# A change to a kernel

A Trainium2 kernel in Tile. Each change is traced through the code before it is run; then its result is given, and at the end why.

## The inputs

From the reference program:

~~~python
kernel_name = 'mk_seq_preln_d4_jaxref_r8_3be235'
~~~

The reference program's inputs, by name, type and shape:

~~~text
L0_attn_x: float32 [2, 1024, 128]
L0_attn_ln_g: float32 [128]
L0_attn_ln_b: float32 [128]
L0_attn_W_in: float32 [128, 512]
L0_attn_conv_w: float32 [256, 4]
L0_attn_conv_b: float32 [256]
L0_attn_W_xp: float32 [256, 40]
L0_attn_W_dt: float32 [8, 256]
L0_attn_b_dt: float32 [256]
L0_attn_A_log: float32 [256, 16]
L0_attn_D_param: float32 [256]
L0_attn_W_out: float32 [256, 128]
L0_attn_res_scale: float32 [1]
L0_ffn_wg: float32 [32, 128]
L0_ffn_w1: float32 [32, 128, 128]
L0_ffn_w2: float32 [32, 128, 128]
L0_ffn_w3: float32 [32, 128, 128]
L0_ffn_sw1: float32 [128, 128]
L0_ffn_sw2: float32 [128, 128]
L0_ffn_sw3: float32 [128, 128]
L1_attn_wq: float32 [128, 128]
L1_attn_w_down: float32 [128, 64]
L1_attn_wk_up: float32 [64, 128]
L1_attn_wv_up: float32 [64, 128]
L1_attn_wo: float32 [128, 128]
L1_ffn_router_w: float32 [128, 8]
L1_ffn_router_b: float32 [8]
L1_ffn_w1: float32 [8, 128, 512]
L1_ffn_b1: float32 [8, 512]
L1_ffn_w2: float32 [8, 512, 128]
L1_ffn_b2: float32 [8, 128]
L1_ffn_ow1: float32 [128, 512]
L1_ffn_ob1: float32 [512]
L1_ffn_ow2: float32 [512, 128]
L1_ffn_ob2: float32 [128]
L2_attn_Wq: float32 [128, 128]
L2_attn_Wk: float32 [128, 128]
L2_attn_Wv: float32 [128, 128]
L2_attn_Wo: float32 [128, 128]
L2_ffn_weight: float32 [128, 128]
L2_ffn_alpha: float32 [1]
L2_ffn_bias: float32 [128]
L3_attn_qkv_w: float32 [128, 384]
L3_attn_qkv_b: float32 [384]
L3_attn_qn_scale: float32 [8]
L3_attn_qn_bias: float32 [8]
L3_attn_kn_scale: float32 [8]
L3_attn_kn_bias: float32 [8]
L3_attn_ttt_gate: float32 [128, 512]
L3_attn_ttt_val: float32 [128, 512]
L3_attn_ttt_proj: float32 [512, 128]
L3_attn_proj_w: float32 [128, 128]
L3_attn_proj_b: float32 [128]
L3_ffn_router_w: float32 [7, 128]
L3_ffn_w_gate: float32 [7, 128, 512]
L3_ffn_w_up: float32 [7, 128, 512]
L3_ffn_w_down: float32 [7, 512, 128]
L3_ffn_sw_gate: float32 [1, 128, 512]
L3_ffn_sw_up: float32 [1, 128, 512]
L3_ffn_sw_down: float32 [1, 512, 128]
~~~

## The kernel

This version passes the check below. Parts that the changes do not touch are left out, as marked.

~~~python
from contextlib import ExitStack
import numpy as np
import concourse.bass as bass
import concourse.tile as tile
from concourse import mybir
from concourse.ap import dram_disjoint_views
F32 = mybir.dt.float32
BF16 = mybir.dt.bfloat16
I32 = mybir.dt.int32
AF = mybir.ActivationFunctionType
ALU = mybir.AluOpType
AX = mybir.AxisListType
# ... lines 13 to 18 left out
B = 2
L = 1024
TPB = L // P
CH = 512
# ... lines 23 to 42 left out
def _constants():
# ... lines 44 to 57 left out
    ang = np.outer(np.arange(L, dtype=np.float32), inv).astype(np.float32)
# ... lines 59 to 70 left out
class Room:
    def __init__(self, ap):
        self.ap, self.at, self.made = ap, 0, {}
    def tile(self, shape, dtype, tag=None, name=None, **kw):
        n = int(np.prod(shape[1:]))
        if tag not in self.made:
            assert self.at + n <= self.ap.shape[1], (tag, self.at, n)
            self.made[tag] = self.at, n
            self.at += n
        at, m = self.made[tag]
        assert m == n, tag
        v = self.ap[0 : shape[0], at : at + n]
        if dtype != F32:
            v = v.bitcast(dtype)
        if len(shape) == 2:
            return v
        names = "abc"[: len(shape) - 1]
        return v.rearrange(f"p ({' '.join(names)}) -> p {' '.join(names)}", **dict(zip(names, shape[1:])))
class Route:
    E, CAP, K, HB = 32, 320, 4, NT // 2
    W = D + 2 * K + 1
    def __init__(self, net, pool, keep, h):
# ... lines 93 to 107 left out
        s = slice(h * self.HB, (h + 1) * self.HB)
        self.nc.vector.tensor_copy(self.xf[:, :, self.W - 1 : self.W], net.tok[:, s].unsqueeze(2))
    def tile(self, tag, *shape):
        return self.pool.tile([P, self.HB, *shape], F32, tag=tag, name=tag)
# ... lines 112 to 123 left out
    def apply(self, x):
# ... lines 125 to 129 left out
        for i in range(self.HB):
            src, out = self.half(x)[:, i, :], self.xf[:, i, 0:D]
            if i % 2:
                nc.vector.tensor_scalar(out, src, mv[:, i, 0:1], r[:, i : i + 1], ALU.subtract, ALU.mult)
            else:
                nc.scalar.activation(out, src, AF.Identity, bias=m[:, i : i + 1], scale=r[:, i : i + 1])
# ... lines 136 to 227 left out
class Net:
# ... lines 229 to 231 left out
    def pool(self, ctx, name, bufs=1, **kw):
        return ctx.enter_context(self.tc.tile_pool(name=name, bufs=bufs, **kw))
    def psum(self, ctx, name, bufs=1):
        return self.pool(ctx, name, bufs, space=PSUM)
# ... lines 236 to 246 left out
    def row(self, pool, src, width, tag):
        t = pool.tile([P, width], F32, tag=tag, name=tag)
        self.nc.sync.dma_start(t, src.partition_broadcast(P))
# ... lines 250 to 259 left out
    def ln_stats(self, x, tiles, g):
        nc = self.nc
        st, mv, rstd = tiles
        s = slice(4 * g, 4 * g + 4)
# ... lines 264 to 269 left out
    def ln_apply(self, x, out, tiles, g):
        nc = self.nc
        st, mv, rstd = tiles
        s = slice(4 * g, 4 * g + 4)
# ... lines 274 to 288 left out
        tiles = self.ln_tiles(pool, tag)
        for g in range(NT // 4):
            self.ln_group(x, out, tiles, g)
    def transpose_tokens(self, src, dst, ps, tag="tp"):
        for g in range(NT // 4):
            t = ps.tile([P, CH], F32, tag=tag, name=tag)
            for j in range(4):
                self.tr(t[:, j * P : (j + 1) * P], src[:, 4 * g + j, :])
            self.evac(dst[:, g * CH : (g + 1) * CH], t)
    def softmax(self, src, out, G, pool):
        nc = self.nc
        mx = pool.tile([P, NT], F32, tag="smx", name="smx")
        nc.vector.tensor_reduce(mx, src, AX.X, ALU.max)
        nc.vector.tensor_tensor(out, src, mx.unsqueeze(2).to_broadcast([P, NT, G]), ALU.subtract)
# ... lines 303 to 355 left out
    def setup(self):
# ... lines 357 to 363 left out
        at = 0
        for n, w in _CONST_COLS[:-2]:
            setattr(self, n, tab[:, at : at + w])
            at += w
# ... lines 368 to 375 left out
        self.dram = self.pool(self.ctx, "dram", space=DRAM)
        self.none = self.dram.tile([3, 4 * L], BF16, name="none", tag="none")
# ... lines 378 to 380 left out
    def rows(self):
        self.xe0 = self.dram.tile([32 * 320, 137], F32, name="xe0", tag="xe0")
        self.oe0 = self.dram.tile([4 * N + 1, D], F32, name="oe0", tag="oe0")
        self.xe1 = self.dram.tile([8 * 160, D], F32, name="xe1", tag="xe1")
        self.oe1 = self.dram.tile([8 * 160 + 1, D], F32, name="oe1", tag="oe1")
        self.xe3 = self.dram.tile([38 * P, 133], F32, name="xe3", tag="xe3")
        self.oe3 = self.dram.tile([2 * N + 1, D], F32, name="oe3", tag="oe3")
# ... lines 388 to 428 left out
    def mamba(self, weights, route=None, ins=None):
# ... lines 430 to 432 left out
        G = L // CH
# ... lines 434 to 449 left out
        lw = keep.tile([P, 2, L], F32, tag="lw", name="lw")
        cd = self.dram.tile([NS, N], F32, name="cd", tag="cd")
        with first as ctx2:
# ... lines 453 to 456 left out
            xnT = pa.tile([P, B, L + 3], F32, tag="xnT", name="xnT")
            up = pa.tile([P, B, L + 3], F32, tag="up", name="up")
# ... lines 459 to 462 left out
            both = [(b, hf) for b in range(B) for hf in range(2)]
            def cols(b, g):
                return slice(b * L + g * CH, b * L + (g + 1) * CH)
# ... lines 466 to 468 left out
            cv = pa.tile([P, B, L], F32, tag="cv", name="cv")
            def moments(g):
                s = slice(4 * g, 4 * g + 4)
# ... lines 472 to 499 left out
            with tc.manual_schedule(engines={mybir.EngineType.PE, mybir.EngineType.Activation}):
# ... lines 501 to 509 left out
                for b in range(B):
# ... lines 511 to 517 left out
                for b in range(B):
# ... lines 519 to 524 left out
                    nc.vector.tensor_scalar(
                        v, up[:, b, 0:L], conv[:, 0:1], vecs[:, 0, 1:2], ALU.mult, ALU.add
                    )
                    for k in range(1, 4):
                        nc.vector.scalar_tensor_tensor(
                            v, up[:, b, k : k + L], conv[:, k : k + 1], v, ALU.mult, ALU.add
# ... lines 531 to 540 left out
                def steps(b, hf):
                    t = ps2.tile([P, L], F32, tag="dt", name="dt")
# ... lines 543 to 549 left out
                    e = es[b, hf] = pa.tile([P, L], F32, tag=f"e{b}{hf}", name="e")
                    nc.scalar.activation(e, t, AF.Abs, bias=bias)
                    nc.vector.tensor_scalar(dt[:, hf, b * L : (b + 1) * L], t, bias, 0.0, ALU.add, ALU.max)
                for b in range(B):
# ... lines 554 to 560 left out
                    nc.scalar.activation(u2[:, 1, b * L : (b + 1) * L], cv[:, b, :], AF.Silu)
# ... lines 562 to 572 left out
                for b in range(B):
# ... lines 574 to 578 left out
                    tok = slice(b * L, (b + 1) * L)
                    nc.sync.dma_start(cd[:, tok], cb[0:NS, tok])
                    t = ps.tile([P, TPB, NS], F32, tag="a", name="bt")
                    for i in range(TPB):
                        o = b * L + i * P
# ... lines 584 to 593 left out
                for b, hf in both:
                    tok = slice(b * L, (b + 1) * L)
# ... lines 596 to 608 left out
        with ExitStack() as ctx2:
# ... lines 610 to 612 left out
            units = [(b, n + m, hf) for b in range(B) for n in range(0, NS, 2) for hf in range(2) for m in range(2)]
            made, carried, tags = {}, {}, {}
            ys = {}
            states = [(b, n) for b in range(B) for n in range(NS)]
            def scale(k, half):
                b, n = states[k]
                if half == 0:
                    c = sc.tile([P, L], F32, tag="c", name="c")
                    nc.sync.dma_start(c, cd[n, b * L : (b + 1) * L].partition_broadcast(P))
# ... lines 622 to 629 left out
            def make(u):
                b, n, hf = units[u]
                dBT, c = tags[b, n]
                dA = sc.tile([P, L], F32, tag="dA", name="dA")
                nc.scalar.activation(dA, dt[:, hf, b * L : (b + 1) * L], AF.Exp, scale=am[:, hf, n : n + 1])
                t = ps_b.tile([P, L], F32, tag="b", name="dBu")
# ... lines 636 to 641 left out
            def carry(u):
                dA, t, c = made.pop(u)
                h = sc.tile([P, L], F32, tag="h", name="h")
                nc.vector.tensor_tensor_scan(h, dA, t, 0.0, ALU.mult, ALU.add)
                hc = sc.tile([P, L], F32, tag="hc", name="hc", bufs=2)
                nc.gpsimd.tensor_tensor(hc, h, c, ALU.mult)
                carried[u] = hc
            def add(u):
                b, n, hf = units[u]
                if n == 0:
                    ys[hf] = ps_y.tile([P, L], F32, tag=f"y{hf}", name=f"y{hf}")
                hc = carried.pop(u)
                for g in range(G):
                    s = slice(g * CH, (g + 1) * CH)
                    self.mm(ys[hf][:, s], self.ident, hc[:, s], start=n == 0, stop=n == NS - 1)
            def close(b, hf):
                tok = slice(b * L, (b + 1) * L)
                yt = sc.tile([P, L], F32, tag="h", name="yt")
# ... lines 660 to 663 left out
            def project(b, g):
                o = ps_b.tile([P, 4, D], F32, tag="b", name="o")
                for i in range(4):
                    for hf in range(2):
                        at = b * L + (4 * g + i) * P
                        self.mm(
                            o[:, i, :], zs[:, hf, at : at + P], w_out[:, hf, :],
                            start=hf == 0, stop=hf == 1,
                        )
                s = slice(b * TPB + 4 * g, b * TPB + 4 * g + 4)
# ... lines 674 to 679 left out
            def ring():
                return ps_b.tile([P, L], F32, tag="b", name="ring")
# ... lines 682 to 703 left out
            with tc.manual_schedule(engines={eng.PE, eng.Activation, eng.Pool}):
# ... lines 705 to 708 left out
                for u in range(len(units)):
# ... lines 710 to 716 left out
                    for f in after.get(u, ()):
# ... lines 718 to 730 left out
    def moe0(self, first, ins, begin_next=None):
# ... lines 732 to 737 left out
        with ExitStack() as ctx:
# ... lines 739 to 755 left out
            def shared(g):
                xfT = (first, second)[g // 2].xfT
                s = slice(g % 2 * CH, (g % 2 + 1) * CH)
# ... lines 759 to 768 left out
                s = slice(4 * g, 4 * g + 4)
                nc.vector.tensor_tensor(x[:, s, :], x[:, s, :], o, ALU.add)
            pairs = {}
            def take(q):
# ... lines 773 to 775 left out
                ta = ps.tile([P, CH], F32, tag="o", name="ta")
                tb = ps.tile([P, CH], F32, tag="o2", name="tb")[:, 0:P]
                for j in range(4):
                    self.tr(ta[:, j * P : (j + 1) * P], xe[:, j, 0:D])
                self.tr(tb, xe[:, 4, 0:D])
                nc.scalar.copy(xeT[:, 0:512], ta)
# ... lines 782 to 786 left out
                dst = wk.tile([P, 5], I32, tag="dst", name="dst", bufs=5)
# ... lines 788 to 796 left out
                nc.vector.tensor_scalar(dst, row, float(4 * N), None, ALU.min)
                pairs[q] = [xeT, w, dst]
            def into(q):
                xeT = pairs[q][0]
                hT = wk.tile([P, 640], F32, tag="hT", name="hT")
                for m in range(2):
                    e = 2 * q + m
                    s = slice(m * CAP, (m + 1) * CAP)
# ... lines 805 to 811 left out
            def out_of(q):
                hT, w, dst = pairs.pop(q)
# ... lines 814 to 827 left out
                for j in range(5):
                    nc.gpsimd.indirect_dma_start(
                        out=outs[5 * q + j],
                        out_offset=bass.IndirectOffsetOnAxis(ap=dst[:, j : j + 1], axis=0),
# ... lines 832 to 870 left out
            for g in range(NCHUNK):
                s = slice(4 * g, 4 * g + 4)
# ... lines 873 to 877 left out
    def attn1_begin(self, ctx, after=None):
        nc, a = self.nc, self.a
        po = self.pool(ctx, "a_one", side="right")
        wo = po.tile([P, D], F32, tag="wo", name="wo")
        nc.sync.dma_start(wo, a["L1_attn_wo"])
        sets = []
        fixed = po.tile([7, 2, P], BF16, tag="fixed", name="fixed")
        if after is not None:
            nc.gpsimd.tensor_copy(fixed[0:1, :, 0:1], after.unsqueeze(1).to_broadcast([1, 2, 1]))
        nc.vector.tensor_copy(fixed[:, 0, :], self.rowq[0:7, :])
        nc.vector.tensor_copy(fixed[:, 1, :], self.rowk[0:7, :])
        for n in range(3):
            s = []
            for k, m in enumerate("qk"):
                t = po.tile([P, 4, L], BF16, tag=f"{m}s{n}", name=f"{m}s")
                nc.sync.dma_start(
                    t[72:79].rearrange("p j (i t) -> p (j i) t", t=P),
                    fixed[:, k : k + 1, :].to_broadcast([7, 4 * TPB, P]),
                )
                s.append(t)
            sets.append(s)
        stacks = self.stacks("a")
        nc.sync.dma_start(self.none.rearrange("r (p n) -> (r p) n", p=16), self.nought)
        wq = po.tile([P, 2, D], F32, tag="wq", name="wq")
        nc.sync.dma_start(wq[:, 0, :], a["L1_attn_wq"])
        wd = po.tile([P, 64], F32, tag="wd", name="wd")
        nc.sync.dma_start(wd, a["L1_attn_w_down"])
        wk = po.tile([64, 2, D], F32, tag="wk", name="wk")
        nc.sync.dma_start(wk[:, 0, :], a["L1_attn_wk_up"])
        wv = po.tile([64, D], F32, tag="wv", name="wv")
        nc.sync.dma_start(wv, a["L1_attn_wv_up"])
        cs = po.tile([P, 2, L], F32, tag="cs", name="cs")
        nc.scalar.dma_start(cs.rearrange("p k l -> p (k l)"), a["consts"][:, TAB : TAB + 2 * L])
        for w in (wq, wk):
            v = w.rearrange("p s (c t) -> p s c t", t=2)
            nc.gpsimd.tensor_copy(v[:, 1, :, 0], v[:, 0, :, 1])
            nc.gpsimd.tensor_copy(v[:, 1, :, 1], v[:, 0, :, 0])
        return wo, sets, stacks, wq, wd, wk, wv, cs
    def attn1(self, ctx, begun, load_next=None):
        nc, tc, x = self.nc, self.tc, self.x
        H, HD = 16, 8
        scale = float(1.0 / np.sqrt(np.float32(HD)))
        wo, sets, stacks, wq, wd, wk, wv, cs = begun
        pv = self.pool(ctx, "a_v", side="right")
# ... lines 922 to 929 stand in the diff
        with ExitStack() as ctx2:
            pl = self.pool(ctx2, "a_l", side="right")
            pt = self.pool(ctx2, "a_t", bufs=2, side="right")
            ps = self.psum(ctx2, "a_ps", bufs=6)
            h = pl.tile([P, NT, D], F32, tag="h", name="h")
            hT = pl.tile([P, N], F32, tag="hT", name="hT")
            latT = pl.tile([64, N], F32, tag="latT", name="latT")
            self.layernorm(x, h, pl, "l")
            self.transpose_tokens(h, hT, ps, "a")
            for g in range(NCHUNK):
                s = slice(g * CH, (g + 1) * CH)
                t = ps.tile([P, CH], F32, tag="a", name="lat")
                self.mm(t[:64, :], wd, hT[:, s])
                self.evac(latT[:, s], t[:64, :])
            for g in range(NCHUNK):
                s = slice(g * CH, (g + 1) * CH)
                l = slice(g % 2 * CH, (g % 2 + 1) * CH)
                for m, (w, src) in enumerate(((wq, hT), (wk, latT))):
                    rot = []
                    for k in range(2):
                        t = ps.tile([P, CH], F32, tag="a", name="qk")
                        self.mm(t, w[:, k, :], src[:, s])
                        r = pt.tile([P, CH], F32, tag=f"r{k}", name="r")
                        nc.vector.tensor_tensor(r, t, cs[:, k, l], ALU.mult)
# ... lines 954 to 961 stand in the diff
                    self.mm(t, latT[:, n * P : (n + 1) * P], wv)
                    nc.scalar.copy(
                        vs[n // TPB][:, n % TPB, :, 0:HD], t.rearrange("p (h c) -> p h c", h=H)
                    )
        pw = self.pool(ctx, "a_w", bufs=2, side="right")
        ps_m = self.psum(ctx, "a_m", bufs=2)
        ps_s = self.psum(ctx, "a_s", bufs=3)
        ps_o = self.psum(ctx, "a_o")
        o = ps_o.tile([P, CH], F32, tag="o", name="o")
        nc.vector.memset(o, 0.0)
        later = []
        placed = set()
        def maxima(u, half):
            qs, ks = sets[u % 3]
            nm = pn.tile([P, 4, 4], F32, tag="nm", name="nm")
            if half:
                nm2 = pn.tile([P, 4, 4, 2], F32, tag="nm2", name="nm2")
            for i in range(4 * half, 4 * half + 4):
                lo, nk = i * P, (i + 1) * P
                for c in range(0, nk, CH):
                    e = min(c + CH, nk)
                    m = min(e, lo)
                    for pr in range(2):
                        s = ps_m.tile([P, 2, CH], F32, tag="m", name="s")
                        for jj in range(2):
                            j = 2 * pr + jj
                            for r, f, l in ((75, c, m), (79, max(c, lo), e)):
                                if l > f:
                                    self.mm(s[:, jj, f - c : l - c], qs[:r, j, lo:nk], ks[:r, j, f:l])
                        js = slice(2 * pr, 2 * pr + 2)
                        if half:
                            nc.vector.tensor_reduce(nm2[:, js, i % 4, c // CH], s[:, :, : e - c], AX.X, ALU.max)
                        else:
                            nc.vector.tensor_reduce(
                                nm[:, js, i % 4], s[:, :, : e - c], AX.X, ALU.max, negate=True
                            )
                        yield 0.2 + 2 * (e - c) / 960
            if half:
                nc.vector.tensor_reduce(nm, nm2, AX.X, ALU.max, negate=True)
            nb = pn.tile([P, 3, 4, 4], BF16, tag="nb", name="nb")
            nr = pn.tile([P, 4, 4], F32, tag="nr", name="nr")
            nc.gpsimd.tensor_copy(nb[:, 0], nm)
# ... lines 1004 to 1006 left out
            def place():
# ... lines 1008 to 1016 left out
                placed.add((u, half))
            later.append([5, place])
        outs = {}
        def attend(u, qc):
            b, g = u // 4, u % 4
            qs, ks = sets[u % 3]
            if (b, qc) not in outs:
                outs[b, qc] = pw.tile([P, 4, CH], F32, tag=f"oS{qc}", name="oS")
            last = 4 * qc + 3
            def values(kb, at, p):
                for j in range(4):
                    self.mm(
                        o[32 * j : 32 * j + HD + 1, at:], vs[b][:, kb, 4 * g + j, :],
                        p[:, j, : CH - at], start=kb == 0, stop=kb == last,
                    )
            waiting = None
            for kb in range(last + 1):
                at = max(0, kb * P - qc * CH)
                w = CH - at
                q0 = qc * CH + at
                d = P if kb >= 4 * qc else 0
                kk = slice(kb * P, (kb + 1) * P)
                p = pw.tile([P, 4, CH], F32, tag="p", name="p", bufs=3)
                for pr in (1, 0):
                    ss = [ps_s.tile([P, CH], F32, tag="s", name="sT") for _ in range(2)]
                    for jj in range(2):
                        j = 2 * pr + jj
                        for r, f, l in ((79, 0, d), (75, d, w)):
                            if l > f:
                                self.mm(ss[jj][:, f:l], ks[:r, j, kk], qs[:r, j, q0 + f : q0 + l])
                    for jj in range(2):
                        nc.scalar.activation(p[:, 2 * pr + jj, :w], ss[jj][:, :w], AF.Exp, scale=scale)
                    yield 0.3 + 2 * w / 1200
                if waiting is not None:
                    values(*waiting)
                waiting = (kb, at, p)
            def end(waiting=waiting, oS=outs[b, qc]):
                values(*waiting)
                nc.scalar.copy(oS[:, g, :], o)
                if pieces:
                    pieces.pop(0)(oS[0:1, g, 0:1])
                if g == 3:
                    self.outputs(oS, wo, b * TPB + 4 * qc, pw, ps_s, later)
            later.append([1, end])
        pieces = []
        if load_next is not None:
            self.loaded, piece = load_next()
            pieces = [lambda after, e=e: piece(e, after) for e in range(8)]
        with tc.manual_schedule(engines={mybir.EngineType.PE}):
            units = [(u, half if u < 7 else 1 - half) for u in range(8) for half in range(2)]
# ... lines 1067 to 1074 stand in the diff
        hi, mid, lo = parts = [pool.tile([P, CH], BF16, tag=f"part{c}", name="part", bufs=4) for c in range(3)]
        r = pool.tile([P, CH], F32, tag="rest", name="rest")
        nc.scalar.copy(hi, v)
# ... lines 1078 to 1098 stand in the diff
            while later and later[0][0] <= 0:
                later.pop(0)[1]()
        while A:
# ... lines 1102 to 1109 stand in the diff
                if c is None:
                    ready[m] = tm + 7.0
                    M.pop(0)
                else:
                    tm += c
            elif can_a:
                if (u, part) not in ga:
                    ga[u, part] = attend(u, part)
                    ta = max(ta, ready[u, part])
                c = next(ga[u, part], None)
                if c is None:
# ... lines 1121 to 1126 stand in the diff
        while later:
            tick()
    def outputs(self, o, wo, n, pw, ps, later):
        steps = [self.project1(o[:, :, i * P : (i + 1) * P], wo, n + i, pw, ps) for i in range(4)]
        for k in range(6):
            for i in range(4):
                if 0 <= k - i < 3:
                    later.append([len(later) + 1, steps[i][k - i]])
    def project1(self, o, wo, n, pw, ps):
        nc, x = self.nc, self.x
        st = {}
        def first():
            t = ps.tile([P, 4, P], F32, tag="s", name="ot")
            for g in range(4):
                self.tr(t[:, g, :], o[:, g, :])
            th = t.rearrange("p g (j c) -> p (g j) c", j=4)
            rs = pw.tile([P, 16], F32, tag="rs", name="rs")
            nc.vector.reciprocal(rs, th[:, :, 8])
            st["os"] = pw.tile([P, 16, 8], F32, tag="os", name="os", bufs=3)
            nc.vector.tensor_tensor(
                st["os"], th[:, :, 0:8], rs.unsqueeze(2).to_broadcast([P, 16, 8]), ALU.mult
            )
        def second():
            t = ps.tile([P, 4, P], F32, tag="s", name="oT")
            self.tr(t[:, 0, :], st["os"].rearrange("p h d -> p (h d)"))
            st["oT"] = pw.tile([P, P], F32, tag="oT", name="oT", bufs=3)
            nc.scalar.copy(st["oT"], t[:, 0, :])
        def third():
            t = ps.tile([P, 4, P], F32, tag="s", name="pr")
            self.mm(t[:, 0, :], st["oT"], wo)
            nc.vector.tensor_tensor(x[:, n, :], x[:, n, :], t[:, 0, :], ALU.add)
        return first, second, third
    def load_moe1(self):
        nc, a = self.nc, self.a
        t = self.big()
        w1 = t[:, 0:4096].rearrange("p (e h) -> p e h", e=8)
        w2 = t[:, 4096:8192].rearrange("p (e c d) -> p e c d", e=8, c=4)
        def piece(e, after=None):
            for k, (w, src) in enumerate((
                (w1[:, e], a["L1_ffn_w1"][e]),
                (w2[:, e], a["L1_ffn_w2"][e].rearrange("(c p) d -> p c d", p=P)),
            )):
                if after is not None:
                    at = 4096 * k + CH * e
                    nc.gpsimd.tensor_copy(t[0:1, at : at + 1], after)
                nc.sync.dma_start(w, src)
# ... lines 1173 to 1270 left out
                for c in range(4):
                    self.mm(oa, hT[:, c, 0:128], w2[:, e, c, :], start=c == 0, stop=c == 3)
                for c in range(4):
                    self.mm(ob, hT[:, c, 128:160], w2[:, e, c, :], start=c == 0, stop=c == 3)
                oe = wk.tile([P, 2, D], F32, tag="oe", name="oe")
                be = b2[:, e * D : (e + 1) * D]
                nc.vector.tensor_tensor(oe[:, 0, :], oa, be, ALU.add)
                nc.vector.tensor_tensor(oe[:32, 1, :], ob, be[:32], ALU.add)
                nc.sync.dma_start(self.oe1[e * CAP : e * CAP + 128, :], oe[:, 0, :])
                nc.sync.dma_start(self.oe1[e * CAP + 128 : (e + 1) * CAP, :], oe[:32, 1, :])
            for i in range(NT):
                gt = wk.tile([P, D], F32, tag="gt", name="gt", bufs=4)
                nc.gpsimd.indirect_dma_start(
                    out=gt,
                    out_offset=None,
                    in_=self.oe1,
                    in_offset=bass.IndirectOffsetOnAxis(ap=idx[:, i : i + 1], axis=0),
                )
                nc.vector.tensor_tensor(x[:, i, :], x[:, i, :], gt, ALU.add)
    def attn2(self):
        nc, a, x, tc = self.nc, self.a, self.x, self.tc
        H, HD, KW = 16, 8, 192
        scale = float(1.0 / HD**0.5)
        with ExitStack() as ctx:
            po = self.pool(ctx, "b_one")
            wT = po.tile([P, 4, D], F32, tag="wT", name="wT")
            maskq = po.tile([P, 3, KW], BF16, tag="maskq", name="maskq")
            nc.vector.tensor_copy(maskq, self.bandq.unsqueeze(1).to_broadcast([P, 3, KW]))
            nc.vector.memset(maskq[:, 0, 0:64], NEG)
            maskk = po.tile([P, 2, KW], BF16, tag="maskk", name="maskk")
            nc.vector.tensor_copy(maskk, self.bandk.unsqueeze(1).to_broadcast([P, 2, KW]))
            vs = [po.tile([P, TPB, H, HD + 1], F32, tag=f"v{b}", name="v") for b in range(B)]
            for t in vs:
                nc.gpsimd.memset(t[:, :, :, HD : HD + 1], 1.0)
            sets = []
            fixed = po.tile([3, P], BF16, tag="fixed", name="fixed")
            nc.vector.tensor_copy(fixed, self.rowk[0:3, :])
            for n in range(3):
                s = [po.tile([P, 4, L], BF16, tag=f"{m}s{n}", name=f"{m}s") for m in "qk"]
                nc.sync.dma_start(
                    s[1][72:75].rearrange("p j (i t) -> p (j i) t", t=P),
                    fixed.unsqueeze(1).to_broadcast([3, 4 * TPB, P]),
# ... lines 1313 to 1320 stand in the diff
                pt = self.pool(ctx2, "b_t", bufs=2)
                ps = self.psum(ctx2, "b_ps", bufs=6)
                raw = pl.tile([P, 4, D], F32, tag="raw", name="raw")
                for k, name in enumerate(("Wq", "Wk", "Wv", "Wo")):
                    nc.sync.dma_start(raw[:, k, :], a["L2_attn_" + name])
                t = ps.tile([P, 4, D], F32, tag="a", name="wtp")
                for k in range(4):
                    self.tr(t[:, k, :], raw[:, k, :])
                nc.vector.tensor_copy(wT, t)
                h = pl.tile([P, NT, D], F32, tag="h", name="h")
                hT = pl.tile([P, N], F32, tag="hT", name="hT")
                self.layernorm(x, h, pl, "l")
                self.transpose_tokens(h, hT, ps, "a")
                for g in range(NCHUNK):
                    s = slice(g * CH, (g + 1) * CH)
                    for k in range(2):
                        t = ps.tile([P, CH], F32, tag="a", name="qk")
                        self.mm(t, wT[:, k, :], hT[:, s])
# ... lines 1339 to 1346 stand in the diff
                        self.mm(t, hT[:, n * P : (n + 1) * P], wT[:, 2, :])
                        nc.scalar.copy(
                            vs[n // TPB][:, n % TPB, :, 0:HD], t.rearrange("p (h c) -> p h c", h=H)
                        )
            pw = self.pool(ctx, "b_w", bufs=2)
            ps_m = self.psum(ctx, "b_m", bufs=2)
            ps_s = self.psum(ctx, "b_s", bufs=3)
            ps_o = self.psum(ctx, "b_o")
            o = ps_o.tile([P, CH], F32, tag="o", name="o")
            nc.vector.memset(o, 0.0)
            later = []
            placed = set()
            def maxima(u, half):
                qs, ks = sets[u % 3]
                nm = pn.tile([P, 4, 4], F32, tag="nm", name="nm")
                for i in (4 * half, 4 * half + 2):
                    for pr in range(2):
                        s = ps_m.tile([P, 2, CH], F32, tag="m", name="s")
                        for jj in range(2):
                            m = maskq[:, 0:2] if i == 0 else maskq[:, 1:3]
                            self.mm(
                                s[:, jj, 0 : 2 * KW], self.eye, m.rearrange("p c w -> p (c w)"), stop=False
                            )
                        for ii in range(2):
                            lo = 0 if i + ii else 64
                            q0 = (i + ii) * P
                            for jj in range(2):
                                j = 2 * pr + jj
                                self.mm(
                                    s[:, jj, ii * KW + lo : (ii + 1) * KW], qs[:72, j, q0 : q0 + P],
                                    ks[:72, j, q0 - 64 + lo : q0 + P], start=False, stop=ii == 1,
                                )
                        nc.vector.tensor_reduce(
                            nm[:, 2 * pr : 2 * pr + 2, i % 4 : i % 4 + 2],
                            s[:, :, 0 : 2 * KW].rearrange("p j (i w) -> p j i w", i=2), AX.X, ALU.max, negate=True,
                        )
                        yield 1.0
                nb = pn.tile([P, 3, 4, 4], BF16, tag="nb", name="nb")
                nr = pn.tile([P, 4, 4], F32, tag="nr", name="nr")
                nc.gpsimd.tensor_copy(nb[:, 0], nm)
                nc.gpsimd.tensor_tensor(nr, nm, nb[:, 0], ALU.subtract)
                nc.gpsimd.tensor_copy(nb[:, 1], nr)
                nc.gpsimd.tensor_tensor(nb[:, 2], nr, nb[:, 1], ALU.subtract)
                def place():
# ... lines 1391 to 1399 left out
                    placed.add((u, half))
                later.append([5, place])
            outs = {}
            def attend(u, _):
                b, g = u // 4, u % 4
                qs, ks = sets[u % 3]
                waiting, before = None, None
                def values(kb, p, before):
                    qc = kb // 4
                    if (b, qc) not in outs:
                        outs[b, qc] = pw.tile([P, 4, CH], F32, tag=f"oS{qc}", name="oS")
                    for k in range(2):
                        c = (kb + k) % 4 * P
                        for j in range(4):
                            self.mm(
                                o[32 * j : 32 * j + HD + 1, c : c + P], vs[b][:, kb + k, 4 * g + j, :],
                                p[:, j, k * KW : k * KW + P], stop=kb + k == 0,
                            )
                        if kb + k:
                            q = p if k else before
                            at = (k ^ 1) * KW + P
                            for j in range(4):
                                self.mm(
                                    o[32 * j : 32 * j + HD + 1, c : c + 64], vs[b][:, kb + k - 1, 4 * g + j, :],
                                    q[:, j, at : at + 64], start=False,
                                )
                    if kb % 4 == 2:
                        oS = outs[b, qc]
                        nc.scalar.copy(oS[:, g, :], o)
                        if g == 3:
                            self.outputs(oS, wT[:, 3, :], b * TPB + 4 * qc, pw, ps_s, later)
                for kb in range(0, TPB, 2):
                    p = pw.tile([P, 4, 2 * KW], F32, tag="p", name="p", bufs=4)
                    w = 2 * KW if kb < TPB - 2 else KW + P
                    for pr in (1, 0):
                        ss = [ps_s.tile([P, CH], F32, tag="s", name="sT") for _ in range(2)]
                        for jj in range(2):
                            self.mm(ss[jj][:, :w], self.eye, maskk.rearrange("p c w -> p (c w)")[:, :w], stop=False)
                        for k in range(2):
                            k0 = (kb + k) * P
                            wk = min(KW, L - k0)
                            for jj in range(2):
                                j = 2 * pr + jj
                                self.mm(
                                    ss[jj][:, k * KW : k * KW + wk], ks[:75, j, k0 : k0 + P],
                                    qs[:75, j, k0 : k0 + wk], start=False, stop=k == 1,
                                )
                        for jj in range(2):
                            nc.scalar.activation(p[:, 2 * pr + jj, :w], ss[jj][:, :w], AF.Exp, scale=scale)
                        yield 1.0
                    if waiting is not None:
                        values(*waiting)
                    waiting = (kb, p, before)
                    before = p
                later.append([1, lambda: values(*waiting)])
# ... lines 1455 to 1461 stand in the diff
        with ExitStack() as ctx:
            po = self.pool(ctx, "t_one")
            ps = self.psum(ctx, "t_ps", bufs=2)
            ps1 = self.psum(ctx, "t_ps1")
            w = po.tile([P, D], F32, tag="w", name="w")
            nc.sync.dma_start(w, a["L2_ffn_weight"])
            alpha = self.row(po, a["L2_ffn_alpha"], 1, "alpha")
            bias = self.row(po, a["L2_ffn_bias"], D, "bias")
            dl = po.tile([P, 2], F32, tag="dl", name="dl")
            nc.vector.tensor_reduce(dl[:, 0:1], w, AX.X, ALU.add, apply_absolute_value=True)
            t = ps1.tile([P, P], F32, tag="s", name="s")
            self.mm(t[:, 0:1], self.ones, dl[:, 0:1])
            nc.vector.tensor_scalar(dl[:, 0:1], t[:, 0:1], 1.0 / (D * D), 0.7, ALU.mult, ALU.mult)
            nc.vector.tensor_scalar_mul(dl[:, 1:2], dl[:, 0:1], -1.0)
            lt = po.tile([P, D], F32, tag="lt", name="lt")
            wt = po.tile([P, D], F32, tag="wt", name="wt")
            nc.vector.tensor_scalar(lt, w, dl[:, 1:2], None, ALU.is_lt)
            nc.vector.scalar_tensor_tensor(wt, w, dl[:, 0:1], lt, ALU.is_gt, ALU.subtract)
            nc.vector.tensor_scalar_mul(wt, wt, alpha)
            wT = po.tile([P, D], F32, tag="wT", name="wT")
            t = ps1.tile([P, P], F32, tag="s", name="wtp")
            self.tr(t, wt)
            nc.vector.tensor_copy(wT, t)
            h = po.tile([P, NT, D], F32, tag="h", name="h")
            hT = po.tile([P, N], F32, tag="hT", name="hT")
            self.layernorm(x, h, po, "l")
            self.transpose_tokens(h, hT, ps)
            for g in range(4):
                s = slice(4 * g, 4 * g + 4)
                nc.gpsimd.tensor_tensor(
                    x[:, s, :], x[:, s, :], bias.unsqueeze(1).to_broadcast([P, 4, D]), ALU.add
                )
                t = ps.tile([P, 4, D], F32, tag="o", name="o")
                for j in range(4):
                    n = 4 * g + j
                    self.mm(t[:, j, :], hT[:, n * P : (n + 1) * P], wT)
                nc.vector.tensor_tensor(x[:, s, :], x[:, s, :], t, ALU.add)
    def newton_schulz(self, accs, grad_scale, pool, ps_a, ps, ps_s):
        nc = self.nc
        ca, cb, cc = 3.4445, -4.775, 2.0315
        W = 512
        R3 = range(3)
        if self.nsc is None:
# ... lines 1505 to 1515 left out
        def steps(am, rm, k):
            pm = [None] * 3
            for i in range(k):
                q, last = [], i == k - 1
                for n in R3:
                    t = ps_a.tile([P, P], F32, tag=f"acc{n}", name="AR")
                    self.mm(t, am[n], rm[n])
                    q.append(small("Q", n))
                    nc.vector.tensor_tensor(q[n], t, da, ALU.add)
                if not last:
                    u = []
                    for n in R3:
                        t = ps.tile([P, P], F32, tag="big", name="U")
                        self.mm(t, am[n], q[n])
                        u.append(small("U", n))
                        nc.scalar.copy(u[n], t)
                    for n in R3:
                        t = ps_a.tile([P, P], F32, tag=f"acc{n}", name="A")
                        self.mm(t, q[n], u[n])
                        am[n], rm[n] = small("A", n), small("R", n)
# ... lines 1536 to 1550 left out
        for n, acc in enumerate(accs):
# ... lines 1552 to 1556 left out
            xs.append(g)
        xts = []
        for n, g in enumerate(xs):
# ... lines 1560 to 1564 left out
            xts.append(xt)
# ... lines 1566 to 1576 left out
        for n in R3:
            t = gram(xts[n], n)
            am.append(small("A", n))
            rm.append(small("R", n))
# ... lines 1581 to 1594 left out
        for n in R3:
            t = gram(xts[n], n)
            am[n], rm[n] = small("A", n), small("R", n)
# ... lines 1598 to 1605 left out
        for n, g in enumerate(xs):
            t = ps.tile([P, W], F32, tag="big", name="x")
            self.mm(t, pm[n], g)
            out.append(t)
        return out
    def ttt(self):
# ... lines 1612 to 1614 left out
        with ExitStack() as ctx:
# ... lines 1616 to 1687 left out
            with ExitStack() as ctx2:
# ... lines 1689 to 1694 left out
                for _ in range(STEPS):
                    acc = [ps_a.tile([P, W], F32, tag=f"acc{n}", name=f"acc{n}") for n in range(3)]
                    for i in range(NT):
                        tk = slice(i * P, (i + 1) * P)
# ... lines 1699 to 1740 left out
                    for th, g in zip((gate, val, pjT), xs):
# ... lines 1742 to 1746 left out
            with ExitStack() as ctx2:
                wk = self.pool(ctx2, "l_o", bufs=2)
                ps = self.psum(ctx2, "l_ops", bufs=2)
                for g in range(NCHUNK):
                    s = slice(g * CH, (g + 1) * CH)
# ... lines 1752 to 1766 left out
                    ts_ = slice(4 * g, 4 * g + 4)
# ... lines 1768 to 1771 left out
    def load_moe3(self):
        nc, a = self.nc, self.a
        v = self.big().rearrange("p (e k h) -> p e k h", e=8, k=3)
        for e in range(8):
            pre, at = ("L3_ffn_w_", e) if e < 7 else ("L3_ffn_sw_", 0)
            nc.sync.dma_start(v[:, e, 0, :], a[pre + "gate"][at])
            nc.sync.dma_start(v[:, e, 1, :], a[pre + "up"][at])
            nc.sync.dma_start(
                v[:, e, 2, :].rearrange("p (c d) -> p c d", c=4),
                a[pre + "down"][at].rearrange("(c p) d -> p c d", p=P),
            )
        return v
    def moe3(self, wts):
        nc, a, x, tc = self.nc, self.a, self.x, self.tc
        E, TL = 7, 38
        with ExitStack() as ctx:
# ... lines 1788 to 1882 left out
            def hidden(g, c):
                if c == 0:
                    shared[g] = wk.tile([P, 4, CH], F32, tag="hT", name="hT")
                s = slice(g * CH, (g + 1) * CH)
                hc = slice(c * P, (c + 1) * P)
# ... lines 1888 to 1893 left out
            def down(g):
# ... lines 1895 to 1902 left out
                s = slice(4 * g, 4 * g + 4)
# ... lines 1904 to 1907 left out
            def take(q):
# ... lines 1909 to 1913 left out
                t = ps.tile([P, CH], F32, tag="tp", name="ta")
# ... lines 1915 to 1921 left out
                dst = wk.tile([P, 4], I32, tag="dst", name="dst", bufs=3)
# ... lines 1923 to 1935 left out
                nc.vector.tensor_scalar(dst[:, :m], row[:, :m], float(2 * N), None, ALU.min)
                groups[q // 4] = xeT, w, dst
            def into(t):
                at = nc.values_load(
                    off[0:1, t : t + 1], engines=[mybir.EngineType.PE], min_val=0, max_val=6 * 1536,
                    skip_runtime_bounds_check_because="it is at most 6 times 1536 by the minimum above",
# ... lines 1942 to 1946 left out
                self.mm(G, tok, flat[:, bass.ds(at, CH)])
                self.mm(U, tok, flat[:, bass.ds(at + CH, CH)])
                nc.scalar.activation(h, G, AF.Silu)
                nc.vector.tensor_tensor(h, h, U, ALU.mult)
                tiles[t] = [at, h]
# ... lines 1952 to 1959 left out
            def out_of(t):
                at, hT = tiles.pop(t)
                _, w, dst = groups[t // 4]
                o = ps.tile([P, 4, D], F32, tag="o", name="oe")[:, 0, :]
                for c in range(4):
                    self.mm(
                        o, hT[:, c * P : (c + 1) * P], flat[:, bass.ds(at + (2 * CH + c * P), P)],
# ... lines 1967 to 1970 left out
                nc.gpsimd.indirect_dma_start(
                    out=outs[t],
                    out_offset=bass.IndirectOffsetOnAxis(ap=dst[:, t % 4 : t % 4 + 1], axis=0),
# ... lines 1974 to 2015 left out
            for g in range(NCHUNK):
                s = slice(4 * g, 4 * g + 4)
# ... lines 2018 to 2068 left out
def kernel(**inputs):
# ... lines 2070 to 2082 left out
    out = nc.dram_tensor("out_0_dram", (B, L, D), F32, kind="ExternalOutput").ap()
# ... lines 2084 to 2087 left out
~~~

## The check

Each version is built for the chip and then run in the instruction-level simulator with its race detector on. The run must end, and the outputs must be finite and agree with the reference within bounds. A version can fail by a data race, a semaphore race, a deadlock, NaN or inf, wrong values, a read of memory that it has not written, or a refusal by the build. The simulator fills memory that was never written with NaN and refuses most reads of bytes that still belong to an earlier tile. Tile gives a tile its slot at its first write; tiles of one tag take their slots in the order in which the code first writes them, while other ready work may be reordered; a deadlock over slots is found when the kernel is built.

## Change 1, to the kernel above

~~~diff
--- before.py
+++ after.py
@@ -922,8 +922,8 @@
         vs = [pv.tile([P, TPB, H, HD + 1], F32, tag=f"v{b}", name="v") for b in range(B)]
         for t in vs:
             nc.gpsimd.memset(t[:, :, :, HD : HD + 1], 1.0)
-        def expand(u):
-            self.expand(u, sets, stacks)
+        def expand(u, only=None):
+            self.expand(u, sets, stacks, only)
             if u >= 3:
                 nc.sync.dma_start(sets[u % 3][0][72:75], self.none.rearrange("p (j l) -> p j l", j=4))
         pn = self.pool(ctx, "a_n", bufs=2, side="right")
@@ -954,8 +954,10 @@
                         rot.append(r)
                     nc.gpsimd.tensor_tensor(rot[0], rot[0], rot[1], ALU.add)
                     self.split3(rot[0], m, g, stacks, pt)
+                if g < 2:
+                    expand(0, g)
                 if g == 1:
-                    for u in range(3):
+                    for u in range(1, 3):
                         expand(u)
                 for n in range(4 * g, 4 * g + 4):
                     t = ps.tile([P, D], F32, tag="a", name="v")
@@ -1067,8 +1069,11 @@
             self.interleave(list(units), list(units), maxima, attend, placed, expand, later)
     def stacks(self, tag):
         return [
-            [self.dram.tile([16 * r, L], BF16, name=f"{tag}{m}{b}", tag=f"{tag}{m}{b}") for m, r in (("q", 24), ("k", 40))]
-            for b in range(B)
+            [
+                [self.dram.tile([16 * r, L // n], BF16, name=f"{tag}{m}{b}{i}", tag=f"{tag}{m}{b}{i}") for i in range(n)]
+                for m, r in (("q", 24), ("k", 40))
+            ]
+            for b, n in ((0, 2), (1, 1))
         ]
     def split3(self, v, keys, g, stacks, pool):
         nc = self.nc
@@ -1078,21 +1083,27 @@
         nc.gpsimd.tensor_tensor(r, v, hi, ALU.subtract)
         nc.scalar.copy(mid, r)
         nc.vector.tensor_tensor(lo, r, mid, ALU.subtract)
-        s = slice(g % 2 * CH, (g % 2 + 1) * CH)
-        t = stacks[g // 2][keys].rearrange("(h c d) n -> c h d n", h=16, d=8)
+        to = stacks[g // 2][keys]
+        s = slice(0, CH) if len(to) > 1 else slice(g % 2 * CH, (g % 2 + 1) * CH)
+        t = to[g % len(to)].rearrange("(h c d) n -> c h d n", h=16, d=8)
         eng = nc.gpsimd if g > 1 else nc.sync
         for c in range(5 if keys else 3):
             eng.dma_start(t[c, :, :, s], parts[c % 3])
-    def expand(self, u, sets, stacks):
-        for dst, src in zip(sets[u % 3], stacks[u // 4]):
-            v = src.rearrange("(h r) n -> r h n", h=16)[:, 4 * (u % 4) : 4 * (u % 4) + 4, :]
-            for s in range(3):
-                at = 0 if dst is sets[u % 3][0] else 8 * s
-                self.nc.sync.dma_start(dst[24 * s : 24 * s + 24], v[at : at + 24])
-    def interleave(self, M, A, maxima, attend, placed, expand, later):
+    def expand(self, u, sets, stacks, only=None):
+        halves = stacks[u // 4][0]
+        w = L // len(halves)
+        for i in range(len(halves)):
+            if only is not None and i != only:
+                continue
+            for dst, src in zip(sets[u % 3], stacks[u // 4]):
+                v = src[i].rearrange("(h r) n -> r h n", h=16)[:, 4 * (u % 4) : 4 * (u % 4) + 4, :]
+                for s in range(3):
+                    at = 0 if dst is sets[u % 3][0] else 8 * s
+                    self.nc.sync.dma_start(dst[24 * s : 24 * s + 24, :, i * w : (i + 1) * w], v[at : at + 24])
+    def interleave(self, M, A, maxima, attend, placed, expand, later, hold=0.0):
         gm, ga = {}, {}
         tm = ta = 0.0
-        ready = {}
+        ready, brought = {}, {}
         def tick():
             for e in later:
                 e[0] -= 1
@@ -1102,8 +1113,9 @@
             u, part = A[0]
             can_m = bool(M) and (M[0][0] < 3 or all(v > M[0][0] - 3 for v, _ in A))
             can_a = (u, part) in placed
-            if can_m and not (can_a and max(ta, ready[u, part]) <= tm):
-                m = M[0]
+            free = max(tm, brought.get(M[0][0], 0.0)) if can_m else 0.0
+            if can_m and not (can_a and max(ta, ready[u, part]) <= free):
+                m, tm = M[0], free
                 if m not in gm:
                     gm[m] = maxima(*m)
                 c = next(gm[m], None)
@@ -1121,6 +1133,7 @@
                     A.pop(0)
                     if all(v != u for v, _ in A) and u + 3 < 8:
                         expand(u + 3)
+                        brought[u + 3] = ta + hold
                 else:
                     ta += c
             tick()
@@ -1313,8 +1326,8 @@
                 )
                 sets.append(s)
             stacks = self.stacks("b")
-            def expand(u):
-                self.expand(u, sets, stacks)
+            def expand(u, only=None):
+                self.expand(u, sets, stacks, only)
             pn = self.pool(ctx, "b_n", bufs=2)
             with ExitStack() as ctx2:
                 pl = self.pool(ctx2, "b_l")
@@ -1339,8 +1352,10 @@
                         v = pt.tile([P, CH], F32, tag="v", name="v")
                         nc.vector.tensor_copy(v, t)
                         self.split3(v, k, g, stacks, pt)
+                    if g < 2:
+                        expand(0, g)
                     if g == 1:
-                        for u in range(3):
+                        for u in range(1, 3):
                             expand(u)
                     for n in range(4 * g, 4 * g + 4):
                         t = ps.tile([P, D], F32, tag="a", name="v")
@@ -1455,7 +1470,7 @@
             with tc.manual_schedule(engines={mybir.EngineType.PE}):
                 self.interleave(
                     [(u, half) for u in range(8) for half in range(2)], [(u, 1) for u in range(8)],
-                    maxima, attend, placed, expand, later,
+                    maxima, attend, placed, expand, later, hold=6.0,
                 )
     def ternary(self):
         nc, a, x = self.nc, self.a, self.x
~~~

### Trace

1. Diff, in order.
 - attn1 `expand` takes `only`; `expand(0, g)` runs at g = 0 and 1, then units 1 and 2 at g = 1.
 - `stacks` returns lists: batch 0 has two DRAM tiles of width 512 per q/k, batch 1 has one of width 1024. The tag gains `{i}`.
 - `split3` picks the half tile and its column slice.
 - `Net.expand` loops over halves and writes column ranges of the q/k sets.
 - `interleave` gains `hold`, `brought`, `free`. This alters the PE issue order.
 - attn2 gets the same `expand` change and passes `hold=6.0`.

2. Stacks and `split3`. At g = 0 and 1, `to[g % 2]` is tile 0 then tile 1, with columns 0:512 of 512. At g = 2 and 3, `len(to)` is 1, so `to[0]` takes columns 0:512 then 512:1024. Tags such as `aq00`, `aq01`, `ak10`, `bq00` are distinct. Every byte is written.

3. `expand`. For u = 0, w = 512; `only=0` moves [24,4,512] into columns 0:512, and `only=1` into 512:1024. Source rows are `at : at + 24`: q always 0, k 0/8/16, the last ending at 40 of 40. Each half is read after the `split3` calls for both q and k of that g, and Tile tracks the tile. Units 1 and 2 take both halves at g = 1. For u ≥ 4, w = 1024 with i = 0. Rows 72 and up are untouched. This closes.

4. `interleave` names. `free` is 0.0 only when `can_m` is false, and then the M branch is skipped. `ready[u, part]` is read only when placed. `brought[u + 3]` is set where `expand(u + 3)` is traced. No bad key or index exists.

5. Does the new order upset anything relying on ticks? In attn2, each maxima half is four yields of 1.0 plus a None step, and each attend is eight yields of 1.0 plus a None step (s9). The last `values` is deferred by `later.append([1, lambda: values(*waiting)])`, and `tick` pops `later` strictly from the front. At g == 3, `outputs` puts 12 entries there. So the tick count between unit 3's step 7 and unit 4's kb = 4 matters.

6. Clock, new version. Maxima of units 0, 1, 2 end at tm 8, 16, 24, so ready is 15, 23, 31. Attend 0 ends at ta 23, giving `brought[3]` = 29. Unit 3's maxima run 29 to 37, so ready is 44. Attend 1 ends at 31 (`brought[4]` = 37), attend 2 at 39 (`brought[5]` = 45). Unit 4's maxima run 37 to 45, ready 52. Attend 3 runs 44 to 52, and unit 5's maxima 45 to 53. Attend 3's end sets `brought[6]` = 58, so at tm 53 `free` becomes 58 and only attend steps are chosen for a while.

7. Queue of `later`. Ties go to attend. After s6 (ta 49 to 50), maxima (5,0) returns None and appends place with 5; that tick leaves 4, the next maxima step 3. Step s7 (ta 50) resumes after kb = 4, calls `values` for kb = 2, and `kb % 4 == 2` with g == 3 appends the 12 outputs with delays 2 to 13. Ticks:
 - s7: none; M at 50: none; s8: place, o1, o2; M at 51: o3.
 - s9 (`values` of kb = 4, append the deferred `values` of kb = 6): o4.
 - unit 4 s1: o5; M at 52: o6; s2: o7; M None at 53: o8.
 - From here `free` = 58 and ta = 54: s3: o9; s4: o10; s5: o11; s6: o12, the deferred `values` and place (5, 1).

8. Does the same count hold without the hold? The old clock has attend 3 from 39 to 47 and unit 5's maxima from 40 to 48, the same phase up to o8. Then unit 6's maxima start at once: M: o9, s3: o10, M: o11, s4: o12, the deferred `values` and place (5, 1). That lands before s5. The passing order therefore meets this point with one step in hand, and the hold removes two maxima ticks.

9. What do s5 and s6 of unit 4 need? They are kb = 4, with a fresh `p`, tag "p", `bufs=4`. The preceding p tiles are unit 3's kb = 4 and kb = 6, then unit 4's kb = 0 and kb = 2: four slots. The new one needs the slot of unit 3's kb = 4. That tile is `before` in the deferred tuple, and `q = p if k else before` reads it for kb = 6, k = 0. Its last reader is traced after s6.

10. Does PE reach that reader? PE is in `tc.manual_schedule`, so its order is as traced. At s5 it fills two "s" tiles; the Exp that would free them writes the new `p`, which has no slot. `ps_s` has `bufs=3`. The third slot can serve o11 and be freed by its evacuation, then the first sT of s6; the second sT of s6 needs a tile held by the blocked Exp. PE stops there, and the deferred `values` stands behind it. The cycle is PE matmul, "s" slot, Exp, "p" slot, deferred matmul. Reordering ScalarE or VectorE cannot break it, since the missing reader is on PE.

11. A second effect: s5 traces `values` for unit 4's kb = 0, writing `o` columns 0:256 before unit 3's final `nc.scalar.copy(oS[:, g, :], o)`. That would be wrong values if the kernel ran, but the slot cycle is met earlier, at build.

12. Elsewhere: attn1 keeps `hold=0.0`, and its maxima clock stays ahead of the ends of attend, so `brought` adds no forward gap. The omitted body of `place` does not set the tick counts used above.

13. Forecast: the DRAM splitting is sound. The hold in attn2 delays unit 3's deferred `values` past unit 4's kb = 4, which should close a cycle over the "p" and "s" slots. This follows on every schedule, since PE order is fixed, and ranks above the overwritten `o`.

Verdict before the run: it deadlocks (chance of passing: 5 in 100).

### Result

The version deadlocked.

~~~text
DeadlockException: Deadlock detected!
Tile p_9984 (needed by I-9993, InstActivation from kernel.py::1463) is waiting for a slot of tag 'p' (without tag= or offset=, a tile's tag is its name) of pool 'b_w' (bufs=4); all of that tag's slots are held by p_9727, p_9788, p_9883, p_9938.
Tile sT_10000 (needed by I-10002, InstMatmult from kernel.py::243) is waiting for a slot of tag 's' of pool 'b_s' (bufs=3); all of that tag's slots are held by sT_9985, sT_9986, sT_9999.
If the tiles on a line above must be live at the same time, raise bufs= for their tag or give some of them another tag.
  line 2099, in kernel: with tile.TileContext(nc) as tc:
~~~

## Trying a fix

Steps 9 and 10 hold: p_9984 is unit 4's kb = 4 tile, p_9727 the oldest holder, and sT_10000 the matmul stopping PE. `later.append([1, lambda: values(*waiting)])` sits behind the outputs already queued; the entry must go first, whatever the hold. A fifth buffer leaves step 11's overwrite.

~~~diff
--- before.py
+++ after.py
@@ -1467,5 +1467,5 @@
                     waiting = (kb, p, before)
                     before = p
-                later.append([1, lambda: values(*waiting)])
+                later.insert(0, [1, lambda: values(*waiting)])
             with tc.manual_schedule(engines={mybir.EngineType.PE}):
                 self.interleave(
~~~

Inserted in front with count 1, the last `values` of a unit runs in the tick of its final step, so its reads of `p` and the copy of `o` precede the next unit. The new risk: unit 3's second twelve outputs now precede place (5, 1), until about the tick that ends (6, 1). Its `nb` then waits for that place, which needs no later maxima on PE; the two buffers should suffice. A race hidden by the deadlock remains possible. Chance of passing: 83 in 100.

The patched version passed the check.

The pass confirms that a unit's final `values`, put at the head, breaks the slot cycle, and that the check finds no further fault in the patched version; the version was not run on a chip. The patch cures the fault and keeps the DRAM split and `hold=6.0`. It gives up queueing that call behind the output steps. "must go first, whatever the hold" is too strong: the append passed in the kernel before the change, which has no hold. The forecast on place (5, 1) guessed at left-out lines.

## Why change 1 failed

The deciding rule is in the code: `tick` pops only while `later[0][0] <= 0`, so a delay of 1 promises nothing behind entries already queued, while `bufs=4` limits how long a `p` tile can wait for its last reader.

Before the change, unit 6's maxima ran at once and supplied the missing ticks, so the deferred call landed at s4 of unit 4, one step before the slot was needed.

On a chip. The build stops while the instructions are being ordered, so no program exists and nothing reaches a chip.

On a chip. The build stops while the instructions are being ordered, so no program exists and nothing reaches a chip.

The trace in hindsight. The forecast was right. One sentence of step 4 is false and harmless: it says that `free` is 0.0 only when `can_m` is false, but `tm` starts at 0.0, so the first maxima step is taken with `can_m` true and `free` equal to 0.0, which is then the correct time.

Steps 7, 9 and 10 hold and decided it. The result settles the doubt in step 10 whether the third "s" slot would be freed again: the first sT of s6 got it and the second found none.

Step 11's overwrite of `o` columns 0:256 before unit 3's final copy is real in the code, though not run. The patched version lacks it, because the deferred call precedes unit 4's first `values`. Step 12 rested on the left-out body of `place`.

To carry over. When a change alters how steps interleave around a tick-driven queue popped only from the front, recount when each deferred last reader is really traced, and compare that with the first write that needs its tile's slot. An engine kept in manual order cannot take that reader ahead of an instruction that waits on that write.
